# A change to a kernel

A Trainium2 kernel in raw Bass. Each change is traced through the code before it is run; then its result is given, and at the end why.

## The inputs

From the reference program:

~~~python
kernel_name = 'mk_xattn_ffn_d4_seqx_r8_0f51ea'
~~~

The reference program's inputs, by name, type and shape:

~~~text
x: float32 [32, 64, 128]
ctx_1024: float32 [32, 64, 128]
mask_BxS2_bf1: bool [32, 64]
mask_BxSxS2_bk0: bool [32, 64, 64]
L0_xattn_Wq: float32 [128, 128]
L0_xattn_bq: float32 [128]
L0_xattn_Wk: float32 [128, 128]
L0_xattn_bk: float32 [128]
L0_xattn_Wv: float32 [128, 128]
L0_xattn_bv: float32 [128]
L0_xattn_Wo: float32 [128, 128]
L0_xattn_bo: float32 [128]
L0_ffn_w1: float32 [128, 512]
L0_ffn_b1: float32 [512]
L0_ffn_w2: float32 [512, 128]
L0_ffn_b2: float32 [128]
L1_xattn_ln_gamma: float32 [128]
L1_xattn_ln_beta: float32 [128]
L1_xattn_w_q: float32 [128, 1024]
L1_xattn_w_kv: float32 [128, 2048]
L1_xattn_w_out: float32 [1024, 128]
L1_xattn_b_out: float32 [128]
L1_xattn_gate: float32 [1]
L1_ffn_router_w: float32 [128, 14]
L1_ffn_router_b: float32 [14]
L1_ffn_shared_w1: float32 [2, 128, 128]
L1_ffn_shared_b1: float32 [2, 128]
L1_ffn_shared_w2: float32 [2, 128, 128]
L1_ffn_shared_b2: float32 [2, 128]
L1_ffn_routed_w1: float32 [14, 128, 128]
L1_ffn_routed_b1: float32 [14, 128]
L1_ffn_routed_w2: float32 [14, 128, 128]
L1_ffn_routed_b2: float32 [14, 128]
L2_xattn_Wg: float32 [128, 8]
L2_xattn_bg: float32 [8]
L2_xattn_W1: float32 [8, 128, 512]
L2_xattn_b1: float32 [8, 512]
L2_xattn_W2: float32 [8, 512, 128]
L2_xattn_b2: float32 [8, 128]
L2_ffn_w_router: float32 [8, 128]
L2_ffn_w_gate: float32 [8, 352, 128]
L2_ffn_w_up: float32 [8, 352, 128]
L2_ffn_w_down: float32 [8, 128, 352]
L3_xattn_Wq: float32 [128, 128]
L3_xattn_Wk: float32 [128, 128]
L3_xattn_Wv: float32 [128, 128]
L3_xattn_Wo: float32 [128, 128]
L3_ffn_w_gate: float32 [384, 128]
L3_ffn_w_up: float32 [384, 128]
L3_ffn_w_down: float32 [128, 384]
~~~

## The kernel

This version passes the check below. Parts that the changes do not touch are left out, as marked.

~~~python
from contextlib import ExitStack
import concourse.bass as bass
from concourse import mybir
ALU = mybir.AluOpType
ACT = mybir.ActivationFunctionType
F32 = mybir.dt.float32
F32R = mybir.dt.float32r
U8 = mybir.dt.uint8
AX = mybir.AxisListType.X
P = 128
B, S, D = 32, 64, 128
TOK = B * S
NT = TOK // P
GT = 4
NG = NT // GT
GW = GT * P
# ... lines 17 to 21 left out
def live(t):
    return not isinstance(t, int) or 0 <= t < NT
def past(t, k):
    return not isinstance(t, int) or t >= k
def before_end(t, k):
    return not isinstance(t, int) or t < NT - k
# ... lines 28 to 47 left out
        self.sem, self.base = sem, base
# ... lines 49 to 53 left out
    def sb(self, name, shape, dt=F32):
        return self.ctx.enter_context(self.nc.sbuf_tensor(name, shape, dt))
    def ps(self, name, shape, dt=F32):
        return self.ctx.enter_context(self.nc.psum_tensor(name, shape, dt))
    def sem(self, name):
        return self.ctx.enter_context(self.nc.semaphore(name))
    def counted_semaphore(self, name, total):
        sem, base = self.counted.get(name) or (self.sem(name), 0)
# ... lines 62 to 64 left out
    def __init__(self, sh, sb, tag, m, kind="norm"):
# ... lines 66 to 88 left out
class NormAll:
    def __init__(self, sh, m, split):
        self.seen = sh.counted_semaphore("all_stats", NT)
# ... lines 92 to 101 left out
    def tile_stats(self, dve, t):
        out = self.m.stats[:, bass.ds(t, 1), :].rearrange("p o s -> p (o s)")
        dve.bn_stats(out, tile_of(self.m.X, t)).then_inc(self.seen.sem, 1)
    def stats(self, dve, g, seen=False):
        m = self.m
        ts = slice(g * GT, (g + 1) * GT)
        if not seen:
            for t in range(g * GT, (g + 1) * GT):
                self.tile_stats(dve, t)
        dve.wait_ge(*self.seen(g * GT + GT))
        for t in range(g * GT, (g + 1) * GT):
            dve.bn_aggr(m.meanvar[:, t, :], m.stats[:, t, :]).then_inc(self.aggregated.sem, 1)
        dve.wait_ge(*self.aggregated(g * GT + GT))
        dve.tensor_scalar(m.vareps[:, ts], m.meanvar[:, ts, 1], EPS, None, ALU.add).then_inc(self.var_ready.sem, 1)
    def rstd(self, pool, g):
        m = self.m
        ts = slice(g * GT, (g + 1) * GT)
        pool.wait_ge(*self.var_ready(g + 1))
        pool.tensor_tensor(m.rstd[:, ts], m.vareps[:, ts], m.nhalf[:, :].broadcast_to([P, GT]),
                           ALU.pow).then_inc(self.rstd_ready.sem, 1)
    def apply(self, dve, g):
        m = self.m
        dve.wait_ge(*self.rstd_ready(g + 1))
        for i in range(GT):
            t = g * GT + i
            ap = dve.tensor_scalar(m.xn[:, t, :], m.X[:, t, :], m.meanvar[:, t, 0:1], m.rstd[:, t:t + 1],
                                   ALU.subtract, ALU.mult)
        ap.then_inc(self.xn_ready.sem, 1)
    def turn(self, pe, g):
# ... lines 131 to 133 left out
        for i in range(GT):
            tr = pe.transpose(self.bank[:, i * P:(i + 1) * P], self.m.xn[:, g * GT + i, :], self.m.ident[:, :])
        tr.then_inc(self.xnT_ps.sem, 1)
    def evacuate(self, act, g):
        act.wait_ge(*self.xnT_ps(g + 1))
        cols = slice(g * GW, (g + 1) * GW)
# ... lines 140 to 142 left out
    def low_part(self, pool, g):
        pool.wait_ge(*self.xnT_ready(g + 1))
        cols = slice(g * GW, (g + 1) * GW)
        hi, lo = self.split
        pool.tensor_tensor(lo[:, cols], self.m.XNT[:, cols], hi[:, cols], ALU.subtract).then_inc(self.split_ready.sem, 1)
def small_head_attention(sh, m, tag, start, w, bias, masked, early=False):
# ... lines 149 to 152 left out
    with ExitStack() as scope:
        def sb(name, shape, dt=F32):
            return scope.enter_context(nc.sbuf_tensor(f"{tag}_{name}", shape, dt))
        norm = NormAll(sh, m, None) if early else Norm(sh, sb, f"{tag}_ln", m)
        if not early:
            xn = sb("xn", [P, 2, P])
        if not early:
# ... lines 160 to 169 left out
        on = sb("on", [P, 2, P])
        oT = sb("oT", [P, 2, P])
    J0, J1 = m.banks[0], m.banks[1]
    pS, pP, pO, J2 = m.wide[0], m.wide[1], m.banks[6], m.banks[7]
    sv = pS.rearrange("p a (h k) -> p (a h) k", k=S)
    signal = sh.counted_semaphore
    MC = RC = 2 if masked else 1
    vones = signal("vones_set", 5)
    if not early:
        xn_ready, xnT_ready, xnT_ps = signal("xn_ready", NT), signal("xnT_ready", NT), signal("xnT_in_psum", NT)
    L.norm = norm
    q_ps, q_ready = signal("q_in_psum", NT), signal("q_ready", NT)
    k_ps, k_ready, kexp_ready = signal("k_in_psum", NT), signal("k_ready", NT), signal("kexp_ready", NT)
    v_ps, v_ready, ctx1_ready = signal("v_in_psum", NT), signal("v_ready", 2 * NT), signal("ctx1_ready", NT)
    scores_ready, max_chain, sub_ready = signal("scores_ready", NT), signal("max_chain", MC * NT), signal("sub_ready", NT)
    prob_ready, probT_ps, probT_ready = signal("prob_ready", NT), signal("probT_in_psum", 2 * NT), signal("probT_ready", 2 * NT)
    o_ps, rc_chain, on_ready = signal("o_in_psum", NT), signal("rc_chain", RC * NT), signal("on_ready", NT)
    oT_ps, oT_ready, out_ps = signal("oT_in_psum", NT), signal("oT_ready", NT), signal("out_in_psum", NT)
    x_plus_bias = signal("x_plus_bias", NT if bias["o"] is not None else 0)
    x_done = signal("x_done", NT)
    L.done = x_done(NT)
    LO, HI, END = 7, NT - 1, NT + 6
    def tensor(pe):
        if early:
            norm.turn(pe, 2)
        m.begin(pe, start)
# ... lines 196 to 201 stand in the diff
                pe.wait_ge(*q_ready(t))
            else:
                pe.wait_ge(*k_ready(1))
            pe.transpose(J0[:, 0:P], xn[:, p, :], m.ident[:, :]).then_inc(xnT_ps.sem, 1)
        def scores(t, p):
            pe.wait_ge(*q_ready(t + 1))
            pe.wait_ge(*kexp_ready(t + 1))
            if past(t, 1):
                if masked:
                    pe.wait_ge(*max_chain(MC * t - 1))
                else:
                    pe.wait_ge(*sub_ready(t))
            apart(pe, m)
            for b in range(2):
                for u in range(2):
                    rows = slice(u * S, (u + 1) * S)
                    mm = pe.matmul(pS[b * S:(b + 1) * S, u, :], qT[rows, p, b * S:(b + 1) * S],
                                   kexp[rows, p, b].rearrange("p h k -> p (h k)"), start=True, stop=True)
            mm.then_inc(scores_ready.sem, 1)
        def keys(t, p):
            if not early and past(t, 1):
                pe.wait_ge(*xnT_ready(t))
            elif past(t, 2):
# ... lines 225 to 252 left out
        def queries(t, p, last=False):
            if not early:
# ... lines 255 to 257 left out
            x = columns(m.XNT, t, P) if early else xnT[:, p, :]
# ... lines 259 to 272 left out
            pe.matmul(J2[:, P:2 * P], oT[:, p, :], w["o"], start=True, stop=True).then_inc(out_ps.sem, 1)
        def step(n, p):
            q = 1 - p
            if not early and live(n - 1):
                turn_x(n - 1, q)
            if live(n - 2):
                scores(n - 2, p)
            if live(n):
                keys(n, p)
            if live(n - 3):
                turn_probs(n - 3, q)
            if live(n - 2):
                values(n - 2, p)
            if live(n - 4):
                turn_out(n - 4, p)
            if live(n - 1):
                queries(n - 1, q, not live(n))
            if live(n - 3):
                weigh_values(n - 3, q)
            if live(n - 4):
                project(n - 4, p)
        pipeline(pe, step, LO, HI, END)
    def scalar(act):
        if early:
# ... lines 297 to 303 stand in the diff
                act.activation(dst, src, ACT.Copy).then_inc(done.sem, 1)
            else:
                act.activation(dst, src, ACT.Identity, bias=bias).then_inc(done.sem, 1)
        def values(t, p):
# ... lines 308 to 313 stand in the diff
                               ACT.Copy).then_inc(v_ready.sem, 1)
        def step(n, p):
            q = 1 - p
            if not early and live(n - 1):
                t = n - 1
                if past(t, 2):
                    act.wait_ge(*q_ps(t - 1))
                evac(xnT[:, q, :], J0[:, 0:P], xnT_ps, t + 1, xnT_ready)
            if live(n):
                t = n
                if past(t, 2):
                    act.wait_ge(*kexp_ready(t - 1))
                evac(kT[:, p, :], J0[:, 0:P], k_ps, t + 1, k_ready, bias["k"])
            if live(n - 3):
                t = n - 3
                if past(t, 2):
                    act.wait_ge(*o_ps(t - 1))
                for half in range(2):
                    evac(probT[:, q, 4 * half:4 * half + 4, :].rearrange("p c q -> p (c q)"), pP[:, half, :],
                         probT_ps, 2 * t + half + 1, probT_ready)
            if live(n - 4):
                t = n - 4
                if past(t, 2):
                    act.wait_ge(*out_ps(t - 1))
                evac(oT[:, p, :], J2[:, 0:P], oT_ps, t + 1, oT_ready, bias["v"])
            if live(n - 1):
                t = n - 1
                if past(t, 2):
                    act.wait_ge(*scores_ready(t - 1))
                evac(qT[:, q, :], J0[:, 0:P], q_ps, t + 1, q_ready, bias["q"])
            if live(n - 2):
                act.wait_ge(*sub_ready(n - 1))
                pr = prob[:, p].rearrange("p h k -> p (h k)")
                act.activation(pr, pr, ACT.Exp, scale=scale).then_inc(prob_ready.sem, 1)
            if live(n - 2):
                values(n - 2, p)
        pipeline(act, step, LO, HI, END)
    def gpsimd(pool):
# ... lines 352 to 364 stand in the diff
            if live(n):
                t = n
                pool.wait_ge(*k_ready(t + 1))
                if past(t, 2):
                    pool.wait_ge(*scores_ready(t - 1))
                for b in range(2):
                    kk = kT[:, p, b * S:(b + 1) * S].rearrange("p (o k) -> p o k", o=1)
                    ke = pool.tensor_tensor(kexp[:, p, b], kk.broadcast_to([P, HP, S]),
                                            m.hmask[:, :].rearrange("p (h o) -> p h o", o=1).broadcast_to([P, HP, S]),
                                            ALU.mult)
                ke.then_inc(kexp_ready.sem, 1)
                if past(t, 2):
# ... lines 377 to 382 stand in the diff
        if not early:
            norm.rstd(pool, 0, 0, xn_ready)
        pipeline(pool, step, LO, HI, END)
    def vector(dve):
        if early:
            norm.apply(dve, NG - 1)
        m.begin(dve, start)
        def step(n, p):
            q = 1 - p
            if live(n - 5):
                t = n - 5
                dve.wait_ge(*out_ps(t + 1))
                if bias["o"] is not None:
                    dve.wait_ge(*x_plus_bias(t + 1))
                xt = tile_of(m.X, t)
                dve.tensor_tensor(xt, xt, J2[:, P:2 * P], ALU.add).then_inc(x_done.sem, 1)
            if live(n - 6) and tag in m.stats_after:
                dve.wait_ge(*x_done(n - 5))
                m.stats_after[tag].tile_stats(dve, n - 6)
            if live(n - 4):
                t = n - 4
                dve.wait_ge(*o_ps(t + 1))
                ov = pO[:, 0:H * (dh + 1)].rearrange("p (h e) -> p h e", e=dh + 1)
# ... lines 406 to 410 left out
                    dve.wait_ge(*rc_chain(RC * t + 2))
                if past(t, 2):
                    dve.wait_ge(*oT_ps(t - 1))
                dve.tensor_tensor(on[:, p, :].rearrange("p (h d) -> p h d", d=dh), ov[:, :, 0:dh],
                                  rc[:, p, :].rearrange("p (h o) -> p h o", o=1).broadcast_to([P, H, dh]),
                                  ALU.mult).then_inc(on_ready.sem, 1)
            if live(n - 2):
                t = n - 2
                dve.wait_ge(*scores_ready(t + 1))
                if past(t, 2):
                    dve.wait_ge(*probT_ps(2 * t - 2))
                mxb = mx[:, p, :].rearrange("p (h o) -> p h o", o=1).broadcast_to([P, H, S])
                src, c = sv, 0
                if masked:
                    mb = m.maskbias[:, bass.ds(t, 1), :].broadcast_to([P, H, S])
                    dve.tensor_tensor(prob[:, p], sv, mb, ALU.add).then_inc(max_chain.sem, 1)
                    dve.wait_ge(*max_chain(MC * t + 1))
                    src, c = prob[:, p], 1
                dve.tensor_reduce(mx[:, p, :], src, AX, ALU.max).then_inc(max_chain.sem, 1)
                dve.wait_ge(*max_chain(MC * t + c + 1))
                dve.tensor_tensor(prob[:, p], src, mxb, ALU.subtract).then_inc(sub_ready.sem, 1)
            if not early and live(n):
                if past(n, 2):
# ... lines 434 to 439 stand in the diff
        pipeline(dve, step, LO, HI, END)
    L.tensor, L.scalar, L.gpsimd, L.vector = tensor, scalar, gpsimd, vector
    return L
def wide_head_attention(sh, m, tag, start, w):
    nc = sh.nc
    dh = 64
    scale = float(dh) ** -0.5
    L = Layer()
    with ExitStack() as scope:
        def sb(name, shape, dt=F32):
            return scope.enter_context(nc.sbuf_tensor(f"{tag}_{name}", shape, dt))
        outer = Norm(sh, sb, f"{tag}_outer", m)
        inner = Norm(sh, sb, f"{tag}_inner", m, "inner_norm")
        x1 = sb("x1", [P, 2, P])
        xn = sb("xn", [P, 2, P])
        xnT = sb("xnT", [P, 2, P])
        qT = sb("qT", [P, 2, HP, P])
        ctx1 = sb("ctx1", [P, 2, P])
        kT = sb("kT", [P, 2, HP, 2, S])
        v = sb("v", [P, 2, 2, HP, dh])
        prob = sb("prob", [P, 2, H, S])
        probT = sb("probT", [P, 2, HP, P])
        mx = sb("mx", [P, 2, H])
        sm = sb("sm", [P, 2, H])
        rc = sb("rc", [P, 2, H])
        on = sb("on", [P, 2, H * dh])
# ... lines 466 to 473 left out
    def spread(x):
        return x.rearrange("p (c u o) -> p u c o", u=2, o=1).broadcast_to([P, 2, HP, S])
# ... lines 476 to 487 left out
    def tensor(pe):
        m.begin(pe, start)
# ... lines 490 to 532 left out
        def scores(t, p):
# ... lines 534 to 538 left out
            for c in range(HP):
                for b in range(2):
                    for u in range(2):
                        rows, toks = slice(u * S, (u + 1) * S), slice(b * S, (b + 1) * S)
# ... lines 543 to 556 left out
        def weigh_values(t, p):
# ... lines 558 to 562 left out
            for c in range(HP):
                for b in range(2):
                    for u in range(2):
                        rows, toks = slice(u * S, (u + 1) * S), slice(b * S, (b + 1) * S)
# ... lines 567 to 605 left out
    def scalar(act):
        m.begin(act, start)
# ... lines 608 to 653 left out
    def gpsimd(pool):
        m.begin(pool, start)
# ... lines 656 to 668 left out
    def vector(dve):
        m.begin(dve, start)
        def step(n, p):
            q = 1 - p
            if live(n):
                outer.apply(dve, x1[:, p, :], tile_of(m.X, n), n, p).then_inc(x1_ready.sem, 1)
                dve.wait_ge(*x1_ready(n + 1))
                inner.stats(dve, x1[:, p, :], n, p)
            if live(n - 2):
# ... lines 678 to 683 left out
                dve.tensor_tensor(by_bank(prob[:, p]), sv, spread(mx[:, p, :]), ALU.subtract).then_inc(sub_ready.sem, 1)
# ... lines 685 to 688 left out
            if live(n + 1):
                outer.stats(dve, tile_of(m.X, n + 1), n + 1, q)
            if live(n - 3):
# ... lines 692 to 700 left out
                dve.tensor_tensor(by_bank(on[:, q, :].rearrange("p (h d) -> p h d", d=dh)), ov, spread(rc[:, q, :]),
                                  ALU.mult).then_inc(on_ready.sem, 1)
            if live(n - 4):
                t = n - 4
                dve.wait_ge(*out_ps(t + 1))
                xt = tile_of(m.X, t)
                dve.tensor_tensor(tmp[:, p, :], pP[:, 0, 0:P], w["bo"], ALU.add).then_inc(tmp_ready.sem, 1)
                dve.wait_ge(*tmp_ready(t + 1))
                dve.scalar_tensor_tensor(out=xt, in0=tmp[:, p, :], scalar=w["gate"], in1=xt, op0=ALU.mult,
# ... lines 710 to 720 left out
        outer.stats(dve, tile_of(m.X, 0), 0, 0)
# ... lines 722 to 724 left out
def experts(sh, m, tag, start, spec):
# ... lines 726 to 733 left out
        def sb(name, shape, dt=F32):
            return scope.enter_context(nc.sbuf_tensor(f"{tag}_{name}", shape, dt))
# ... lines 736 to 754 left out
    early, after = spec.get("early"), spec.get("then_norm")
# ... lines 756 to 778 left out
    def over_experts(eng, one, middle, late=lambda: None):
# ... lines 780 to 813 left out
    def has(e, k):
        return not isinstance(e, int) or e >= k
    def has_next(e):
        return not isinstance(e, int) or e < E - 1
    def loads(e, p):
        return ND * 8 * (e - p) + ND * 16
    def sync(sp):
        for s, v in weights_here:
            sp.wait_ge(s, v)
        if gated:
            sp.wait_ge(*zeroed(1))
        def one(e, p):
            if has(e, 2):
                if gated:
                    sp.wait_ge(*w_turned_ps(3 * e - 3))
                else:
                    sp.wait_ge(*y_ps(NG * e - NG))
            if gated:
                for k in range(2):
                    src = spec["weights"][k][bass.ds(e, 1)].rearrange("o i h -> (o i) h")
                    sp.dma_start(raw[:, p, k, 0:2 * P].rearrange("p (c h) -> p c h", h=P),
                                 src[0:2 * P, :].rearrange("(c p) h -> p c h", p=P)).then_inc(w_loaded[p].sem, 16)
                    sp.dma_start(raw[0:96, p, k, 2 * P:3 * P], src[2 * P:352, :]).then_inc(w_loaded[p].sem, 16)
                sp.dma_start(raw[:, p, 2, 0:352], spec["weights"][2][bass.ds(e, 1)].rearrange("o h i -> (o h) i")
                             ).then_inc(w_loaded[p].sem, 16)
            else:
                s1, s2, ee = spec["weights"](e)
                sp.dma_start(w1[:, p, :], s1[bass.ds(ee, 1)].rearrange("o d f -> (o d) f")).then_inc(w_loaded[p].sem, 16)
                sp.dma_start(w2[:, p, :, :], s2[bass.ds(ee, 1)].rearrange("o (c p) d -> p (o c) d", p=P)
                             ).then_inc(w_loaded[p].sem, 16)
        over_experts(sp, one, lambda: None)
    def route(pe, g):
# ... lines 846 to 848 left out
        for t in range(g * GT, (g + 1) * GT):
            mm = pe.matmul(J1[:, t * ER:(t + 1) * ER], of[:, t * P:(t + 1) * P], spec["wr"], start=True, stop=True)
        mm.then_inc(lg_ps.sem, 1)
    norm.route = route if early and router == "ctx" else None
    def tensor(pe):
        if norm.route:
            route(pe, 3)
        if early:
            norm.turn(pe, 2)
        m.begin(pe, start)
# ... lines 859 to 861 left out
        for g in range(3 if early else 0, NG):
            norm.turn(pe, g)
            if router == "x" and g:
                for k in range(0 if g == 3 and early else g - 1, g):
# ... lines 866 to 868 left out
        def turn_weights(e, p):
            pe.wait_ge(*w_loaded[p](loads(e, p)))
# ... lines 871 to 883 left out
        def one(e, p):
            if gated:
                pe.wait_ge(*w_turned(3 * e + 3))
            else:
                pe.wait_ge(*w_loaded[p](loads(e, p)))
            pe.wait_ge(*w_split(e + 1))
            def product(out, k, cols):
                ws = slice(k * P, (k + 1) * P)
# ... lines 892 to 894 left out
            def first(g):
                cols = slice(g * GW, (g + 1) * GW)
# ... lines 897 to 911 left out
            def second(e, p, g):
                u = NG * e + g
                for c in range(C):
# ... lines 915 to 919 left out
                    for i in range(GT):
# ... lines 921 to 938 left out
        def middle():
# ... lines 940 to 948 left out
            for g in range(NG):
                if g >= 1:
                    pe.wait_ge(*b2_added(g))
                lo = g * GT % R
                pe.matmul(J1[:, :], gT[:, g * GT // R, :], b2sel[:, lo:lo + GT, :].rearrange("p t d -> p (t d)"),
# ... lines 954 to 959 left out
    def scalar(act):
        for g in range(NG):
            norm.evacuate(act, g)
        m.begin(act, start)
# ... lines 964 to 969 left out
        def turned(e, p):
            for k in range(3):
# ... lines 972 to 974 left out
                dst = w2[:, p].rearrange("p c d -> p (c d)") if k == 2 else w1[:, p, k * C * P:(k + 1) * C * P]
                act.activation(dst, (J0, J1, J0)[k][:, 0:C * P], ACT.Copy).then_inc(w_turned.sem, 1)
        if gated:
            turned(0, 0)
        def one(e, p):
            if not gated:
                act.wait_ge(*w_loaded[p](loads(e, p)))
            def first(g):
# ... lines 983 to 997 left out
                if gated and g == 1 and has_next(e):
                    turned(e + 1, 1 - p)
# ... lines 1000 to 1008 left out
    def split(eng, e, p):
        if gated:
            eng.wait_ge(*w_turned(3 * e + 2))
        else:
            eng.wait_ge(*w_loaded[p](loads(e, p)))
# ... lines 1014 to 1021 left out
    def gpsimd(pool):
# ... lines 1023 to 1026 left out
        if not early:
            m.begin(pool, start)
# ... lines 1029 to 1036 left out
        m.begin(pool, start)
        if E > 1:
            split(pool, 1, 1)
        if spec.get("residual"):
            pool.wait_ge(*xn_ready(NG))
            pool.tensor_tensor(m.X[:, :, :], m.X[:, :, :], xn[:, :, :], ALU.add).then_inc(x_plus.sem, 1)
        if not router:
            pool.wait_ge(*xn_ready(NG))
            pool.tensor_tensor(m.X[:, :, :], m.X[:, :, :],
# ... lines 1046 to 1055 left out
    def vector(dve):
        m.begin(dve, start)
        for g in range(0 if not early else NG, NG):
# ... lines 1059 to 1063 left out
        def link(ins):
            ins.then_inc(g_chain.sem, 1)
# ... lines 1066 to 1117 left out
        def one(e, p):
# ... lines 1119 to 1130 left out
            def second(e, p, g):
# ... lines 1132 to 1135 left out
                if not router:
                    xg = m.X[:, g * GT:(g + 1) * GT, :].rearrange("p t d -> p (t d)")
                    dve.tensor_tensor(xg, xg, y_bank(e, g), ALU.add).then_inc(combined.sem, 1)
                    return
                for i in range(GT):
                    t = g * GT + i
                    st = dve.scalar_tensor_tensor(out=m.X[:, t, :], in0=y_bank(e, g)[:, i * P:(i + 1) * P],
                                                  scalar=gates[:, t, bass.ds(e, 1)], in1=m.X[:, t, :],
# ... lines 1144 to 1150 left out
            order(e, p, first, second, next_norm if after and isinstance(e, int) and e == E - 1 else None)
        def middle():
            if router and spec.get("b2"):
                dve.wait_ge(*combined(NG * (E - 2) - 1))
                for g in range(NG):
                    dve.wait_ge(*b2_ps(g + 1))
                    xg = m.X[:, g * GT:(g + 1) * GT, :].rearrange("p t d -> p (t d)")
# ... lines 1158 to 1164 left out
def quantised_ffn(sh, m, tag, start, w):
    nc = sh.nc
    C = 3
# ... lines 1168 to 1170 left out
    with ExitStack() as scope:
        def sb(name, shape, dt=F32):
            return scope.enter_context(nc.sbuf_tensor(f"{tag}_{name}", shape, dt))
        G, U, SG = sb("gate", [P, K, GW]), sb("up", [P, K, GW]), m.sig
# ... lines 1175 to 1183 left out
    rows_max, turned, one_max, spread_ps = signal("rows_max", 5), signal("rows_turned", 5), signal("one_max", 5), signal("max_spread", 5)
# ... lines 1185 to 1204 left out
    def on(k):
        return not isinstance(k, int) or 0 <= k < K
    def quantise(dve, x, r):
        return dve.tensor_scalar(x, x, ROUND, scale[:, r:r + 1], ALU.subtract, ALU.mult)
    def tensor(pe):
        m.begin(pe, start)
# ... lines 1211 to 1213 left out
        def spread_max(r):
            pe.wait_ge(*rows_max(r + 1))
            pe.transpose(J0[0:1, 0:P], a1[:, r:r + 1], m.ident[:, :]).then_inc(turned.sem, 1)
# ... lines 1217 to 1219 left out
        def gate_up(g):
            pe.wait_ge(*x_q(g + 1))
            for j in range(2 * C):
                if not isinstance(g, int) or g >= 1:
# ... lines 1224 to 1231 left out
        for g in range(NG):
            for c in range(C):
# ... lines 1234 to 1236 left out
                for i in range(GT):
# ... lines 1238 to 1241 left out
    def scalar(act):
        m.begin(act, start)
        for g in range(NG):
            norm.evacuate(act, g)
        def gate_up(g):
            for j in range(2 * C):
                act.wait_ge(*gu_ps(2 * C * g + j + 1))
                apart(act, m)
                act.activation(piece((G, U)[j // C], C * g + j % C), m.banks[2 + j], ACT.Copy).then_inc(gu_here.sem, 1)
        with act.Fori(0, NG) as g:
            gate_up(g)
        def scaled(x, r, done):
            act.activation(x, x, ACT.Identity, bias=m.round[:, 0:1], scale=inv[:, r:r + 1]).then_inc(done.sem, 1)
        act.wait_ge(*inv_set(G_ + 1))
        act.wait_ge(*gu_here(2 * K))
        def gate_pass(n):
            if on(n):
                scaled(piece(G, n), G_, g_a)
            if on(n - 1):
                act.wait_ge(*g_q(n))
                apart(act, m)
                act.activation(piece(SG, n - 1), piece(G, n - 1), ACT.Sigmoid).then_inc(sig.sem, 1)
            if on(n - 2):
                act.wait_ge(*sig(n - 1))
                apart(act, m)
                act.activation(piece(SG, n - 2), piece(SG, n - 2), ACT.Identity, bias=m.round[:, 0:1],
                               scale=65536.0).then_inc(sig_a.sem, 1)
        passes(act, gate_pass, K, 2)
        act.wait_ge(*inv_set(S_ + 1))
        with act.Fori(0, K) as k:
            scaled(piece(G, k), S_, gs_a)
        act.wait_ge(*o_inv(1))
        with act.Fori(0, K) as k:
            scaled(piece(G, k), O_, o_a)
    def gpsimd(pool):
        m.begin(pool, start)
# ... lines 1278 to 1290 left out
    def vector(dve):
        m.begin(dve, start)
# ... lines 1293 to 1300 left out
        def find_scale(r, src, seen, count, by=1.0 / QMAX):
            dve.wait_ge(*seen(count))
            dve.tensor_reduce(a1[:, r:r + 1], src, AX, ALU.max).then_inc(rows_max.sem, 1)
            dve.wait_ge(*turned(r + 1))
# ... lines 1305 to 1312 left out
        def quantise_x(n):
            if isinstance(n, int) and n >= NG:
# ... lines 1315 to 1318 left out
            if not isinstance(n, int) or n >= 1:
# ... lines 1320 to 1372 left out
        for g in range(NG):
            dve.wait_ge(*y_ps(g + 1))
            xg = m.X[:, g * GT:(g + 1) * GT, :].rearrange("p t d -> p (t d)")
# ... lines 1376 to 1378 left out
def late_preparation(sh, m, ins, load):
    C, NB = 3, 12
# ... lines 1381 to 1383 left out
    for k, name in enumerate(("gate", "up")):
        load(raw[:, k, :].rearrange("p (c h) -> p c h", h=P), ins[f"L3_ffn_w_{name}"].rearrange("(c p) h -> p c h", p=P))
    load(raw[:, 2, :], ins["L3_ffn_w_down"])
    chain = sh.sem("qw_chain")
    turned_ps, turned = sh.sem("late_turned_ps"), sh.sem("late_turned")
    mask_valid, mask_set = sh.sem("mask_valid"), sh.sem("mask_set")
    w3_raw, w3 = sh.sb("L3w_raw", [P, 4, P]), m.w3
    for k, c in enumerate("qkvo"):
        load(w3_raw[:, k, :], ins[f"L3_xattn_W{c}"])
    flat = lambda x: x[:, :, :].rearrange("p k f -> p (k f)")
    blocks = lambda x: flat(x).rearrange("p (n b) -> p n b", b=32)
    spread = lambda x: flat(x).rearrange("p (n o) -> p n o", o=1).broadcast_to([P, 3 * NB, 32])
    def vector(dve):
# ... lines 1397 to 1408 left out
        dve.tensor_tensor(blocks(q), blocks(raw), spread(rs), ALU.mult).then_inc(chain, 1)
# ... lines 1410 to 1414 left out
        dve.tensor_tensor(blocks(q), blocks(q), spread(s), ALU.mult).then_inc(chain, 1)
    def tensor(pe):
# ... lines 1417 to 1420 left out
        for k in range(3):
            if k >= 1:
                pe.wait_ge(turned, k)
# ... lines 1424 to 1426 left out
        pe.wait_ge(turned, 4)
    def scalar(act):
        act.wait_ge(turned_ps, 1)
        act.activation(w3[:, :, :].rearrange("p k f -> p (k f)"), m.banks[0], ACT.Copy).then_inc(turned, 1)
        for k in range(3):
            act.wait_ge(turned_ps, k + 2)
            dst = d[:, :] if k == 2 else gu[:, k * C * P:(k + 1) * C * P]
            act.activation(dst, m.banks[1 - k % 2][:, 0:C * P], ACT.Copy).then_inc(turned, 1)
    L = Layer()
    L.tensor, L.scalar, L.vector, L.done = tensor, scalar, vector, (turned, 4)
    return L, {"gu": gu, "d": d}, (mask_set, 2)
def build(nc, ins, out, which=tuple(range(8))):
    ctx = ExitStack()
    with ctx:
        sh = Shared(nc, ctx)
        sb, sem = sh.sb, sh.sem
        class M:
            pass
        m = M()
        m.X = sb("X", [P, NT, D])
        m.ctxT = sb("ctxT", [P, TOK])
        m.xn = sb("xn", [P, NT, P])
        m.XNT = sb("XNT", [P, TOK])
        m.stats, m.meanvar = sb("stats", [P, NT, 6]), sb("meanvar", [P, NT, 2])
        m.vareps, m.rstd = sb("vareps", [P, NT]), sb("rstd", [P, NT])
        m.ident = sb("ident", [P, P])
        m.nhalf = sb("nhalf", [P, 1])
        m.hmask = sb("hmask", [P, HP])
        hmask16 = sb("hmask16", [P, H])
        m.maskbias = sb("maskbias", [P, NT, S])
        m.rowvalid = sb("rowvalid", [P, NT])
        ctx_raw = m.xn
        psum = sh.ps("psum", [P, 8, 512])
        m.banks = [psum[:, i, :] for i in range(8)]
# ... lines 1461 to 1468 stand in the diff
            first_loads.append((dst, src))
        rows, cols = sb("rows", [P, P]), sb("cols", [P, P])
        row = [0]
        rows0, cols0 = sb("rows0", [3, P]), sb("cols0", [P, 3])
        def columns_of(src):
            n = src.shape[0]
            load(rows[row[0]:row[0] + n, :], src)
            row[0] += n
            return cols[:, row[0] - n:row[0]]
        def column(src):
            return columns_of(src.rearrange("(o p) -> o p", o=1))
        def spread(name, src, load=load):
            c = sb(name, [P, src.shape[0]])
            load(c[:, :], src.rearrange("(o n) -> o n", o=1).partition_broadcast(P))
            return c[:, :]
        def matrix(name, src, load=load):
            c = sb(name, [P, src.shape[1]])
# ... lines 1486 to 1493 stand in the diff
        b0["o"] = spread("L0bo", ins["L0_xattn_bo"], load_first)
        w1 = {"q": matrix("L1wq", ins["L1_xattn_w_q"]), "k": matrix("L1wk", ins["L1_xattn_w_kv"][:, 0:1024]),
              "v": matrix("L1wv", ins["L1_xattn_w_kv"][:, 1024:2048]),
              "gamma": column(ins["L1_xattn_ln_gamma"]), "beta": column(ins["L1_xattn_ln_beta"]),
              "bo": spread("L1bo", ins["L1_xattn_b_out"])}
# ... lines 1499 to 1505 stand in the diff
        for name, E, parts in (("L1", 16, [("L1_ffn_routed_b2", 14), ("L1_ffn_shared_b2", 2)]),
                               ("L2", 8, [("L2_xattn_b2", 8)])):
            b2[name] = sb(f"{name}b2rep", [P, D])
            for r in range(P // E):
                at = r * E
                for src, k in parts:
                    load(b2[name][at:at + k, :], ins[src])
                    at += k
        f0b2 = spread("F0b2", ins["L0_ffn_b2"])
        wr1, br1 = matrix("L1wr", ins["L1_ffn_router_w"]), spread("L1br", ins["L1_ffn_router_b"])
        wr2, br2 = matrix("L2wr", ins["L2_xattn_Wg"]), spread("L2br", ins["L2_xattn_bg"])
        wr3 = columns_of(ins["L2_ffn_w_router"])
        b1_0 = columns_of(ins["L0_ffn_b1"].rearrange("(c p) -> c p", p=P))
        b1_1 = columns_of(ins["L1_ffn_routed_b1"])
        columns_of(ins["L1_ffn_shared_b1"])
        b1_1 = cols[:, row[0] - 16:row[0]]
        b1_2 = columns_of(ins["L2_xattn_b1"].rearrange("e (c p) -> (e c) p", p=P))
        m.rev = sb("rev", [P, 16])
        tmask16, tmask8 = sb("tmask16", [P, 8]), sb("tmask8", [P, 16])
        mask_rows, mask_keys = sb("mask_rows", [NT, P], U8), sb("mask_keys", [P, NT, S], U8)
        load(mask_rows[:, :], ins["mask_BxS2_bf1"].rearrange("(t u) s -> t (u s)", u=2))
        load(mask_keys[:, :, :], ins["mask_BxSxS2_bk0"].rearrange("(t u) s k -> (u s) t k", u=2))
        rows_f, m.mask_rows, m.valid = sb("rows_f", [NT, P]), sb("rows_c", [P, NT]), sb("valid", [P, NT, S])
        m.mask_keys = mask_keys
        rows_set, rows_ps, rows_turned = sem("mask_rows_set"), sem("mask_rows_in_psum"), sem("mask_rows_turned")
        m.w3 = sb("L3w", [P, 4, P])
        w3 = {c: m.w3[:, k, :] for k, c in enumerate("qkvo")}
        m.ones, m.round = sb("ones", [P, P]), sb("round", [P, 1])
        late, qw, masks_set = late_preparation(sh, m, ins, load)
        NLOAD = 16 * len(loads)
        def begin(eng, start):
            for s, v in start:
                eng.wait_ge(s, v)
        m.begin = begin
        m.weights_here = []
        m.split_free = []
        m.sig = sb("sig", [P, 12, GW])[:, :, :]
        m.weight_buffers = {tag: (sb(f"{tag}_w1", [P, 2, C * P]), sb(f"{tag}_w2", [P, 2, C, D]))
                            for tag, C in (("E1", 1), ("E2", 4))}
# ... lines 1545 to 1551 stand in the diff
        }
        makers[1] = lambda st: experts(sh, m, "F0", st, dict(
            seen=0 in which, E=1, C=4, func=ACT.Gelu, bo=f0b2,
            weights=lambda e: (ins["L0_ffn_w1"].rearrange("(o d) f -> o d f", o=1),
                               ins["L0_ffn_w2"].rearrange("(o d) f -> o d f", o=1),
                               e), b1=b1_0))
        def weights1(e):
            if isinstance(e, int) and e >= 14:
                return ins["L1_ffn_shared_w1"], ins["L1_ffn_shared_w2"], e - 14
            return ins["L1_ffn_routed_w1"], ins["L1_ffn_routed_w2"], e
        makers[3] = lambda st: experts(sh, m, "E1", st, dict(
            then_norm=4 in which, seen=2 in which,
            E=16, C=1, func=ACT.Gelu, router="x", ER=14, wr=wr1, br=br1, whole=True, residual=True, b2=True,
            b2rep=b2["L1"], tmask=tmask16, b1=b1_1, weights=weights1))
        makers[4] = lambda st: experts(sh, m, "E2", st, dict(
            then_norm=5 in which, early=3 in which,
            late=late if late_inside else None,
            E=8, C=4, func=ACT.Relu, router="ctx", ER=8, wr=wr2, br=br2, whole=False, b2=True,
            b2rep=b2["L2"], tmask=tmask8, b1=b1_2,
            weights=lambda e: (ins["L2_xattn_W1"], ins["L2_xattn_W2"], e)))
        makers[5] = lambda st: experts(sh, m, "E3", st, dict(
            then_norm=6 in which, early=4 in which,
            E=8, C=3, gated=True, router="x", ER=8, wr=wr3, br=None, whole=False,
            weights=(ins["L2_ffn_w_gate"], ins["L2_ffn_w_up"], ins["L2_ffn_w_down"])))
        makers[6] = lambda st: small_head_attention(sh, m, "A3", st + [masks_set, late.done], w3, dict.fromkeys("qkvo"), True, early=5 in which)
        makers[7] = lambda st: quantised_ffn(sh, m, "Q3", st + [late.done], qw)
        early_stats = {0: "A0", 2: "A1"}
        early_norm = {3: "E1", 4: "E2", 5: "E3"}
        late_inside = 4 in which
        layers, st = [], start0
        if which[0] != 0:
            layers.append(Layer())
            layers[0].tensor = layers[0].vector = layers[0].scalar = layers[0].gpsimd = lambda eng: None
            layers[0].done = (turned, NG + 1)
            st = st + [(loaded, NLOAD), (turned, NG + 2)]
        for k in which:
            layers.append(makers[k](st))
            if k - 1 in early_norm and k - 1 in which:
                m.norm_after[early_norm[k - 1]] = layers[-1].norm
            if k - 1 in early_stats and k - 1 in which:
                m.stats_after[early_stats[k - 1]] = layers[-1].norm
            st = [layers[-1].done]
            if k == 0:
                st += [(loaded, NLOAD), (turned, NG + 2)]
        final = layers[-1].done
        stored = sem("stored")
# ... lines 1598 to 1605 stand in the diff
                sp.dma_start(dst, src).then_inc(loaded, 16)
            for L in layers:
                if L.sync:
                    L.sync(sp)
            sp.wait_ge(final[0], final[1])
            sp.dma_start(out.rearrange("(t u) s d -> (u s) t d", u=2), m.X[:, :, :]).then_inc(stored, 16)
            sp.wait_ge(stored, 16)
        @block.gpsimd
        def _(pool):
            pool.memset(m.ident[:, :], 0.0).then_inc(consts, 1)
            pool.memset(m.nhalf[:, :], -0.5).then_inc(consts, 1)
            pool.memset(hmask16[:, :], 1.0).then_inc(consts, 1)
            pool.wait_ge(consts, 3)
            pool.affine_select(out=m.ident[:, :], in_=m.ident[:, :], compare_op=ALU.not_equal, fill=1.0,
                               base=0, pattern=[[-1, P]], channel_multiplier=1).then_inc(consts, 1)
            dh = D // H
            pool.affine_select(out=hmask16[:, :], in_=hmask16[:, :], compare_op=ALU.is_ge, fill=0.0,
                               base=0, pattern=[[-dh, H]], channel_multiplier=1).then_inc(consts, 1)
            pool.wait_ge(consts, 5)
            pool.affine_select(out=hmask16[:, :], in_=hmask16[:, :], compare_op=ALU.is_ge, fill=0.0,
                               base=dh - 1, pattern=[[dh, H]], channel_multiplier=-1).then_inc(consts, 1)
            pool.wait_ge(consts, 6)
            pool.tensor_tensor(m.hmask[:, :], hmask16[:, 0:HP], hmask16[:, HP:H], ALU.add).then_inc(consts, 1)
            pool.iota(m.rev[:, :], pattern=[[-1, 16]], base=16, channel_multiplier=0,
                      allow_small_or_imprecise_dtypes=True).then_inc(consts, 1)
            for tm, E in ((tmask16, 16), (tmask8, 8)):
                pool.memset(tm[:, :], 1.0).then_inc(consts, 1)
            pool.wait_ge(consts, 10)
            for tm, E in ((tmask16, 16), (tmask8, 8)):
                pool.affine_select(out=tm[:, :], in_=tm[:, :], compare_op=ALU.is_ge, fill=0.0,
                                   base=0, pattern=[[-E, P // E]], channel_multiplier=1).then_inc(consts, 1)
            pool.wait_ge(consts, 12)
            for tm, E in ((tmask16, 16), (tmask8, 8)):
                pool.affine_select(out=tm[:, :], in_=tm[:, :], compare_op=ALU.is_ge, fill=0.0,
                                   base=E - 1, pattern=[[E, P // E]], channel_multiplier=-1).then_inc(consts, 1)
            pool.memset(m.ones[:, :], 1.0).then_inc(consts, 1)
            pool.memset(m.round[:, :], ROUND).then_inc(consts, 1)
            pool.wait_ge(consts, 16)
            layers[0].gpsimd(pool)
            pool.wait_ge(loaded, NLOAD)
            for L in layers[1:]:
# ... lines 1647 to 1661 stand in the diff
            pe.wait_ge(*layers[0].done)
            nrow = row[0]
            pe.transpose(m.banks[2][:, 0:nrow], rows[0:nrow, :], m.ident[0:nrow, 0:nrow]).then_inc(turned_ps, 1)
            pe.wait_ge(rows_set, 1)
            pe.transpose(m.banks[3][:, 0:NT], rows_f[:, :], m.ident[0:NT, 0:NT]).then_inc(rows_ps, 1)
            if not late_inside:
                late.tensor(pe)
            for L in layers[1:]:
# ... lines 1670 to 1675 stand in the diff
                act.wait_ge(turned_ps, g + 1)
# ... lines 1677 to 1685 stand in the diff
                late.scalar(act)
            for L in layers[1:]:
                L.scalar(act)
        @block.vector
        def _(dve):
            layers[0].vector(dve)
            dve.wait_ge(loaded, NLOAD)
            dve.tensor_copy(rows_f[:, :], mask_rows[:, :]).then_inc(rows_set, 1)
            dve.wait_ge(rows_ps, 1)
            dve.tensor_copy(m.mask_rows[:, :], m.banks[3][:, 0:NT]).then_inc(rows_turned, 1)
            dve.wait_ge(rows_turned, 1)
            if not late_inside:
                late.vector(dve)
            for L in layers[1:]:
                L.vector(dve)
_INS = [
    "x", "ctx_1024", "mask_BxS2_bf1", "mask_BxSxS2_bk0", "L0_xattn_Wq", "L0_xattn_bq", "L0_xattn_Wk",
    "L0_xattn_bk", "L0_xattn_Wv", "L0_xattn_bv", "L0_xattn_Wo", "L0_xattn_bo", "L0_ffn_w1", "L0_ffn_b1",
    "L0_ffn_w2", "L0_ffn_b2", "L1_xattn_ln_gamma", "L1_xattn_ln_beta", "L1_xattn_w_q", "L1_xattn_w_kv",
    "L1_xattn_w_out", "L1_xattn_b_out", "L1_xattn_gate", "L1_ffn_router_w", "L1_ffn_router_b", "L1_ffn_shared_w1",
    "L1_ffn_shared_b1", "L1_ffn_shared_w2", "L1_ffn_shared_b2", "L1_ffn_routed_w1", "L1_ffn_routed_b1",
    "L1_ffn_routed_w2", "L1_ffn_routed_b2", "L2_xattn_Wg", "L2_xattn_bg", "L2_xattn_W1", "L2_xattn_b1",
    "L2_xattn_W2", "L2_xattn_b2", "L2_ffn_w_router", "L2_ffn_w_gate", "L2_ffn_w_up", "L2_ffn_w_down",
    "L3_xattn_Wq", "L3_xattn_Wk", "L3_xattn_Wv", "L3_xattn_Wo", "L3_ffn_w_gate", "L3_ffn_w_up", "L3_ffn_w_down",
]
def kernel(**inputs):
# ... lines 1712 to 1715 left out
    arrays, ins = {}, {}
    for name in _INS:
        a = np.ascontiguousarray(inputs[name])
        arrays[f"in_{name}"] = a
        ins[name] = nc.dram_tensor(f"in_{name}", a.shape, mybir.dt.from_np(a.dtype), kind="ExternalInput").ap()
    out = nc.dram_tensor("out", (B, S, D), F32, kind="ExternalOutput").ap()
    build(nc, ins, out)
    r = run_bass_kernel_spmd(nc, [arrays], core_ids=[0])
    return r.results[0]["out"]
~~~

## The check

Each version is built for the chip and then run in the instruction-level simulator with its race detector on. The run must end, and the outputs must be finite and agree with the reference within bounds. A version can fail by a data race, a semaphore race, a deadlock, NaN or inf, wrong values, a read of memory that it has not written, or a refusal by the build. The simulator fills memory that was never written with NaN and refuses most reads of bytes that still belong to an earlier tile. The race detector takes semaphore waits and drains, with what follows from them, as order. Queue order serves between TensorE's matmuls and transposes, except in the row-tile case below; on another engine it does not order a compute instruction's write after an earlier compute instruction's read, whatever the distance. It also counts as data races, when nothing orders them, two engines on one PSUM bank and 32-partition quadrant, reads included; two matmuls from different row tiles of one tiling mode into one bank and quadrant; and two Pool instructions in which different Q7 cores both read or both write the same 16 partitions, the cores being counted from each operand's start partition. A wait on an engine's compute instruction covers its earlier compute instructions. Most reads of SBUF or PSUM bytes last written under another tensor's name are refused, padding included.

## Change 1, to the kernel above

~~~diff
--- before.py
+++ after.py
@@ -196,6 +196,8 @@
         if early:
             norm.turn(pe, 3)
             pe.wait_ge(*norm.xnT_ready(NG))
+        if not early:
+            pe.wait_ge(*m.weights0)
         def turn_x(t, p):
             pe.wait_ge(*xn_ready(t + 1))
             if past(t, 1):
@@ -297,7 +299,6 @@
             for g in range(NG):
                 norm.evacuate(act, g)
         m.begin(act, start)
-        act.wait_ge(*vones(5))
         def evac(dst, src, ready, n, done, bias=None):
             act.wait_ge(*ready(n))
             if bias is None:
@@ -308,6 +309,8 @@
             act.wait_ge(*v_ps(t + 1))
             if past(t, 2):
                 act.wait_ge(*o_ps(t - 1))
+            else:
+                act.wait_ge(*vones(5))
             for u in range(2):
                 rows = slice(u * S, (u + 1) * S)
                 act.activation(vbd[rows, p, :, u::2, 0:dh], J1[rows, 0:P].rearrange("p (b c d) -> p b c d", b=2, d=dh),
@@ -352,13 +355,16 @@
         if early:
             for g in range(NG):
                 norm.rstd(pool, g)
-        m.begin(pool, start)
+        if early:
+            m.begin(pool, start)
         pool.memset(vbd[:, :, :, :, :].rearrange("p a b h d -> p (a b h d)"), 0.0).then_inc(vones.sem, 1)
         for u in range(2):
             for a in range(2):
                 pool.wait_ge(*vones(1 + 2 * u + a))
                 pool.memset(vbd[u * S:(u + 1) * S, a, :, u::2, dh:dh + 1], 1.0).then_inc(vones.sem, 1)
         pool.wait_ge(*vones(5))
+        if not early:
+            m.begin(pool, start)
         def step(n, p):
             if not early and live(n + 1):
                 norm.rstd(pool, n + 1, 1 - p, xn_ready)
@@ -377,6 +383,8 @@
                     pool.wait_ge(*v_ps(t - 1))
                 pool.tensor_copy(ctx1[:, p, :], columns(m.ctxT, t, P)).then_inc(ctx1_ready.sem, 1)
                 if bias["o"] is not None:
+                    if isinstance(t, int) and t == 0:
+                        pool.wait_ge(*m.weights0)
                     pool.wait_ge(*xn_ready(t + 1))
                     xt = tile_of(m.X, t)
                     pool.tensor_tensor(xt, xt, bias["o"], ALU.add).then_inc(x_plus_bias.sem, 1)
@@ -434,6 +442,8 @@
                     dve.wait_ge(*xnT_ps(n - 1))
                 norm.apply(dve, xn[:, p, :], tile_of(m.X, n), n, p).then_inc(xn_ready.sem, 1)
             if not early and live(n + 1):
+                if isinstance(n, int) and n == GT - 1:
+                    dve.wait_ge(*m.x_loaded)
                 norm.stats(dve, tile_of(m.X, n + 1), n + 1, q)
         if not early:
             norm.stats(dve, tile_of(m.X, 0), 0, 0)
@@ -1461,8 +1471,11 @@
         m.wide = [psum[:, 2:4, :], psum[:, 4:6, :], psum[:, 6:8, :]]
         loaded, consts, turned_ps, turned = sem("loaded"), sem("consts"), sem("turned_ps"), sem("turned")
         m.passed = sem("passed")
-        ctx_loaded, x_loaded, first_loaded = sem("ctx_loaded"), sem("x_loaded"), sem("first_loaded")
-        loads, first_loads = [], []
+        ctx_loaded = [sem(f"ctx_loaded{g}") for g in range(NG)]
+        x_first_loaded, x_loaded, first_loaded = sem("x_first_loaded"), sem("x_loaded"), sem("first_loaded")
+        m.x_loaded = x_loaded, 16
+        loads, first_loads, bias_loads = [], [], []
+        bias_loaded = sem("bias_loaded")
         def load(dst, src):
             loads.append((dst, src))
         def load_first(dst, src):
@@ -1486,8 +1499,9 @@
             load(c[:, :], src)
             return c[:, :]
         w0, b0 = {}, {}
+        m.weights0 = first_loaded, 80
         for i, k in enumerate("qkv"):
-            load_first(rows0[i:i + 1, :], ins[f"L0_xattn_b{k}"].rearrange("(o p) -> o p", o=1))
+            bias_loads.append((rows0[i:i + 1, :], ins[f"L0_xattn_b{k}"].rearrange("(o p) -> o p", o=1)))
             b0[k] = cols0[:, i:i + 1]
         for k in "kvqo":
             w0[k] = matrix(f"L0w{k}", ins[f"L0_xattn_W{k}"], load_first)
@@ -1499,7 +1513,7 @@
         w1o = sb("L1wo", [P, HP, D])
         load(w1o[:, :, :], ins["L1_xattn_w_out"].rearrange("(c p) d -> p c d", p=P))
         w1["o"] = w1o
-        gate_raw, gate = spread("L1gate_raw", ins["L1_xattn_gate"], load_first), sb("L1gate", [P, 1])
+        gate_raw, gate = spread("L1gate_raw", ins["L1_xattn_gate"]), sb("L1gate", [P, 1])
         w1["gate"] = gate[:, 0:1]
         gate_ready = sem("gate_ready")
         b2 = {}
@@ -1545,7 +1559,7 @@
         m.weight_buffers["F0"] = m.weight_buffers["E2"]
         m.weight_buffers["E3"] = (sb("E3_raw", [P, 2, 3, 3 * P]),)
         m.norm_after, m.stats_after = {}, {}
-        start0 = [(x_loaded, 16), (first_loaded, 16 * len(first_loads)), (consts, 16), (turned, NG + 1)]
+        start0 = [(x_first_loaded, 16), (consts, 16), (turned, NG + 1)]
         makers = {
             0: lambda st: small_head_attention(sh, m, "A0", st, w0, b0, False),
             2: lambda st: wide_head_attention(sh, m, "A1", st + [(gate_ready, 1)], w1),
@@ -1598,8 +1612,12 @@
         block = ctx.enter_context(nc.Block())
         @block.sync
         def _(sp):
-            sp.dma_start(ctx_raw[:, :, :], ins["ctx_1024"].rearrange("(t u) s d -> (u s) t d", u=2)).then_inc(ctx_loaded, 16)
-            sp.dma_start(m.X[:, :, :], ins["x"].rearrange("(t u) s d -> (u s) t d", u=2)).then_inc(x_loaded, 16)
+            ctx_rows, x_rows = (ins[k].rearrange("(t u) s d -> (u s) t d", u=2) for k in ("ctx_1024", "x"))
+            for g in range(NG):
+                ts = slice(g * GT, (g + 1) * GT)
+                sp.dma_start(ctx_raw[:, ts, :], ctx_rows[:, ts, :]).then_inc(ctx_loaded[g], 16)
+            sp.dma_start(m.X[:, 0:GT, :], x_rows[:, 0:GT, :]).then_inc(x_first_loaded, 16)
+            sp.dma_start(m.X[:, GT:NT, :], x_rows[:, GT:NT, :]).then_inc(x_loaded, 16)
             sp.wait_ge(x_loaded, 16)
             sp.wait_ge(first_loaded, 16 * len(first_loads))
             for dst, src in loads:
@@ -1647,15 +1665,15 @@
                 L.gpsimd(pool)
         @block.tensor
         def _(pe):
-            pe.wait_ge(ctx_loaded, 16)
-            pe.wait_ge(consts, 16)
+            pe.wait_ge(consts, 4)
             for g in range(NG):
+                pe.wait_ge(ctx_loaded[g], 16)
                 if g >= 2:
                     pe.wait_ge(turned, g - 1)
                 for i in range(4):
                     tr = pe.transpose(m.banks[g % 2][:, i * P:(i + 1) * P], ctx_raw[:, 4 * g + i, :], m.ident[:, :])
                 tr.then_inc(turned_ps, 1)
-            pe.wait_ge(first_loaded, 16 * len(first_loads))
+            pe.wait_ge(bias_loaded, 48)
             pe.transpose(m.banks[2][:, 0:3], rows0[:, :], m.ident[0:3, 0:3]).then_inc(turned_ps, 1)
             layers[0].tensor(pe)
             pe.wait_ge(loaded, NLOAD)
@@ -1670,6 +1688,8 @@
                 L.tensor(pe)
         @block.scalar
         def _(act):
+            for dst, src in bias_loads:
+                act.dma_start(dst, src).then_inc(bias_loaded, 16)
             for dst, src in first_loads:
                 act.dma_start(dst, src).then_inc(first_loaded, 16)
             for g in range(NG):
@@ -1677,9 +1697,9 @@
                 act.activation(m.ctxT[:, g * GW:(g + 1) * GW], m.banks[g % 2], ACT.Copy).then_inc(turned, 1)
             act.wait_ge(turned_ps, NG + 1)
             act.activation(cols0[:, :], m.banks[2][:, 0:3], ACT.Copy).then_inc(turned, 1)
-            act.wait_ge(first_loaded, 16 * len(first_loads))
+            layers[0].scalar(act)
+            act.wait_ge(loaded, NLOAD)
             act.activation(gate[:, :], gate_raw, ACT.Tanh).then_inc(gate_ready, 1)
-            layers[0].scalar(act)
             act.wait_ge(turned_ps, NG + 2)
             act.activation(cols[:, 0:row[0]], m.banks[2][:, 0:row[0]], ACT.Copy).then_inc(turned, 1)
             if not late_inside:
~~~

### Trace

1. Hunks in order.
- `tensor`, not early: PE gains `pe.wait_ge(*m.weights0)`.
- `scalar`: the top wait `vones(5)` moves into `values`, on the branch for t below 2.
- `gpsimd`: in the non-early case `m.begin` moves after the `vbd` memsets.
- Pool bias add: `m.weights0` is waited at t == 0.
- `vector`: `m.x_loaded` is waited at n == 3, before the stats of tile 4.
- Semaphores: `ctx_loaded` becomes a list of 4; `x_first_loaded` and `bias_loaded` are new.
- The q, k, v biases move to `bias_loads`; `m.weights0 = first_loaded, 80`.
- `gate_raw` moves from `load_first` to `load`.
- `start0` waits `x_first_loaded` and drops `first_loaded` and `x_loaded`.
- `sync`: ctx is loaded in 4 DMAs, x in 2.
- `tensor` block: `consts` 4, one `ctx_loaded[g]` per group, `bias_loaded` 48.
- `scalar` block: bias DMAs first; the gate Tanh goes after `layers[0].scalar`, behind `loaded`.

2. Is 80 the full count? `load_first` is now called for the four matrices of "kvqo" and for `L0bo`: 5 × 16 = 80. The gate and the three biases have left. So 80 is reached only when all five have landed, and no partial DMA count is waited on. `bias_loaded` has 3 DMAs, 48, also the full count. The SP wait `16 * len(first_loads)` is 80 too. The Trainium skill's DMA page says only the full increment means landed data; each wait here asks for exactly that.

3. Who reads the layer 0 weights? PE takes `w["o"]` and the q, k, v matrices in closures that run from `pipeline`, after the new wait. Pool reads `bias["o"]` at t = 0 after its new wait; later tiles follow on the same engine, so the wait covers them. DVE reads no weight in this layer; its X add waits on `x_plus_bias(t + 1)`. ACT reads only `cols0`, which it writes itself, and `m.begin` waits `turned` at NG+1 = 5. The increments are four evacuations plus `cols0`, so 5 is the `cols0` copy. Closed.

4. Is the Pool wait really reached with an int t = 0, and the DVE wait with n = 3? LO = 7. The step guards `live(n - 6)` and `past(t, 2)` with t = n - 5 return true for a loop variable, which holds only from n = 7 on. A dynamic n = 3 would run `live(n - 4)` with tile -1, so trips below LO must be Python integers. The body of `pipeline` is left out, but the guards fix this.

5. X in two parts. DVE `begin` waits `x_first_loaded` 16: tiles 0 to 3. Stats of tile 0 come first, then n = 0, 1, 2 take stats of tiles 1, 2, 3. At n = 3 `norm.stats` asks for tile 4, preceded by `x_loaded` 16. `norm.apply` of tile 4 runs at n = 4, later. Can Pool touch tile 4 too early? Its X add waits `xn_ready(5)`, which is the DVE apply of tile 4, issued after the `x_loaded` wait; the order follows transitively. For tiles 0 to 3 Pool has `begin`. For a middle trip n = 8, tile 9 is behind the same wait. At n = 15 `live(16)` is false and no stats run. `x_done` adds are on DVE itself. The final store waits on `final`. Closed.

6. Shapes of the split DMAs. `"(t u) s d -> (u s) t d"` with u = 2 gives [128, 16, 128]; u steps S·D and s steps D, so the merged partition dim is one stride. A slice of t by `ts` leaves [128, 4, 128]; `m.X[:, 4:16, :]` matches 12 tiles. The destinations are disjoint and cover both tensors whole. The generator yields two access patterns for two names. Legal.

7. PE opening. Is `consts` at 4 the ident? Increments: ident memset 1, nhalf 2, hmask16 3; Pool waits 3; ident `affine_select` 4; hmask16 `affine_select` 5. Could the fifth instruction supply the fourth count? Both are issued without a wait between them. They sit on Pool: the skill's GPSIMD page says the cores may drift between instructions, but completion requires all eight cores, and each core takes its shares in turn. The last core to finish its ident share does so before its hmask share, so the hmask instruction cannot complete first. The check also takes a wait on an engine's instruction as covering earlier ones. PE reads only `m.ident` here. Closed.

8. Turning ctx: g = 0 waits `ctx_loaded[0]`, writes bank 0; g = 1 bank 1; g = 2 waits `turned` 1, i.e. bank 0 is read out; g = 3 waits `turned` 2. `ctx_raw[:, 4g+i]` for i < 4 lies in slice `ts` of the same g. Then `bias_loaded` 48 precedes the transpose of `rows0` into bank 2. ACT reads it at `turned_ps` 5. PE scores overwrite bank 2 only after `begin` has `turned` 5. Closed.

9. `vbd`. Pool's full memset and four ones-memsets now precede `begin` in layer 0. Layer 0 is the first scoped user of that memory, and Pool has already waited `consts` 16. The neighbours wait `vones(1 + 2u + a)` as before. ACT writes `vbd[:, p]` at t = 0 and t = 1 after `vones(5)`; t = 2 waits `o_ps(1)` and ACT's earlier wait stands. PE reads `vbd` through `v_ready`. In layer 6 `begin` stays ahead of the memsets.

10. What else did the old ACT wait carry in layer 6? It ordered ACT behind Pool's earlier work before ACT wrote `kT`. Now ACT has `m.begin(act, start)` and the PE waits `k_ps`. `start` is the experts layer's `done`, plus masks and late. Pool's weight splits there are consumed by PE through `w_split`, ahead of the combined result. Also `norm.rstd` feeds apply, turn and evacuate. The remaining Pool lines of the experts are left out, so only a small residue of doubt stays.

11. Pool's other layer 0 reads: `ctx1` copies `m.ctxT`, and this comes after `begin` with `turned` 5. `kexp` reads `m.hmask`, behind `consts` 16. Fine.

12. Gate. `gate_raw` is filled by a DMA counted in `loaded`; NLOAD is computed after every `load` call, so it includes it. ACT waits NLOAD before Tanh. Could this deadlock? SP issues `loads` after `x_loaded` and `first_loaded`, whose DMAs ACT issued at the very start. PE's `turned_ps` 6 needs `layers[0].done` and `loaded`, neither of which needs the gate. Layer 1 needs `turned` 6, produced by ACT after the gate. Layer 2 needs `gate_ready` 1. No cycle.

13. Resources. Five semaphores are added (3 + 1 + 1); the total cannot be formed from the printed lines. No SBUF tensor is added.

14. Weighing. No fault was found. The riskiest new access is Pool's and DVE's touch of X tiles 4 to 15 without `x_loaded` in `start0`; `dve.wait_ge(*m.x_loaded)` at n = GT - 1 closes it, with `xn_ready` carrying it to Pool. The residue is the dropped `vones` order in layer 6 and the semaphore total. The forecast is a pass.

Verdict before the run: it passes the check (chance of passing: 89 in 100).

### Result

The version passed the check. It also gave the right result on a Trainium2 chip.

## Why change 1 passed

A near version failed with a data race:

~~~text
RaceCondition: Serialization hazard (Pool instruction with Q7 core 0 writing SBUF partitions 64-79 then Pool instruction with Q7 core 4 writing SBUF partitions 64-79): the earlier instruction is Pool instruction #26 and engine Pool is only synchronized with Pool instructions through #25 when the current instruction issues; two Q7 cores both reading, or both writing, the same 16 SBUF partitions at the same time can corrupt data and hang the Pool engine (seen on trn2 hardware). Make the Pool engine wait for the earlier instruction's completion before it issues the current one.
Earlier instruction:
[cut]
~~~

From that version to this one:

~~~diff
--- before.py
+++ after.py
@@ -363,4 +363,5 @@
                 pool.wait_ge(*vones(1 + 2 * u + a))
                 pool.memset(vbd[u * S:(u + 1) * S, a, :, u::2, dh:dh + 1], 1.0).then_inc(vones.sem, 1)
+        pool.wait_ge(*vones(5))
         if not early:
             m.begin(pool, start)
~~~

The change could most easily have broken at the opening of Pool's layer 0 code. The ones-memsets there are now followed by `pool.wait_ge(*vones(5))` and then `m.begin(pool, start)`, which used to precede them.

`pool.memset(vbd[u * S:(u + 1) * S, a, ...], 1.0)` starts at partition 64 when u = 1. The cores count from the start partition, so core 0 writes partitions 64-79. The next Pool compute writes start at partition 0, where core 4 owns 64-79.

The memsets wait `vones(1)` to `vones(4)` between themselves, and the fourth ones-memset raises the count to 5. Nothing in those waits covers that last one. `m.begin` in layer 0 waits `x_first_loaded`, `consts` 16 and `turned` 5, none of which follows from it. Only `pool.wait_ge(*vones(5))` does.

The near version lacks that one line. Its message reports Q7 core 0 and then core 4 writing 64-79, with Pool synchronized through #25 and #26 the earlier instruction. Instruction #26 is likely the u = 1, a = 1 memset. The later one is likely the first `norm.rstd` write; the message does not name it.

The rule comes from the message and the stated check: two Q7 cores may not write the same 16 partitions without a wait or an explicit drain. The skill's GPSIMD page agrees that consecutive Pool instructions are no barrier.

The trace in hindsight. The forecast was right, but its reasons miss the tightest place. Step 9 came nearest: it cites `vones(1 + 2u + a)` for the neighbours and `vones(5)` only for ACT, and never follows the last memset to the next Pool write or counts Q7 cores.

Step 4 is false in "`past(t, 2)` with t = n - 5": in the printed vector code that guard stands under `t = n - 4`, and `live(n - 6)` holds from n = 6. Its conclusion about Python integers below LO still stands, though `pipeline` is left out.

Step 14 names the X tiles as the riskiest access; the near version's run points to the Pool wait. Step 10 rested on left-out expert lines and step 13 on an unformed semaphore total; the pass settles both for the check.

To carry over. When a block of Pool writes that start at partition 64 is moved ahead of a begin, check that a Pool wait or an explicit drain covers its last write before the next Pool instruction starting at partition 0, and count the Q7 cores from each start partition.
